# A change to a kernel

A Trainium2 kernel in raw Bass. Each change is traced through the code before it is run; then its result is given, and at the end why.

## The inputs

From the reference program:

~~~python
kernel_name = 'mk_gnn_resnorm_d1_gnn_r8_572336'
_drawn_inputs = setup_inputs
def setup_inputs(seed: int=0):
    np.random.seed(seed)
    _w = jnp.asarray
    def _rec_inputs():
        import jax
        import jax.numpy as jnp
        _gk = jax.random.key(seed)
        x = -0.0005121 + 1.001 * jax.random.normal(jax.random.fold_in(_gk, 1), (12500, 64), jnp.float32)
        src = jax.random.randint(jax.random.fold_in(_gk, 2), (200000,), 0, 12500, jnp.int32)
        dst = jnp.minimum((12500 * jax.random.uniform(jax.random.fold_in(_gk, 3), (200000,)) ** 2.0).astype(jnp.int32), 99999)
        _o = jnp.argsort(dst, stable=True)
        src = src[_o]
        dst = dst[_o]
        edge_attr_64 = -9.77346e-05 + 0.999888 * jax.random.normal(jax.random.fold_in(_gk, 11), (200000, 64), jnp.float32)
        return (x, src, dst, edge_attr_64)
    x, src, dst, edge_attr_64 = _rec_inputs()
    def _L0_gnn_setup():
        import jax, jax.numpy as jnp
        import numpy as np
        N_NODES = 6250
        N_EDGES = 100000
        EDGE_DIM = 64
        HID = 64
        key = jax.random.key(seed)
        ks = jax.random.split(key, 8)
        hidden_atom_emb = jax.random.normal(ks[0], (N_NODES, HID), dtype=jnp.float32)
        edge_emb = jax.random.normal(ks[1], (N_EDGES, EDGE_DIM), dtype=jnp.float32)
        edge_list = jax.random.randint(ks[2], (N_EDGES, 2), 0, N_NODES, dtype=jnp.int64)
        lim1 = float(np.sqrt(6.0 / (EDGE_DIM + HID)))
        W1 = jax.random.uniform(ks[3], (EDGE_DIM, HID), minval=-lim1, maxval=lim1, dtype=jnp.float32)
        b1 = jnp.zeros((HID,), dtype=jnp.float32)
        lim2 = float(np.sqrt(6.0 / (HID + HID)))
        W2 = jax.random.uniform(ks[4], (HID, HID), minval=-lim2, maxval=lim2, dtype=jnp.float32)
        b2 = jnp.zeros((HID,), dtype=jnp.float32)
        lim3 = 1.414 * float(np.sqrt(6.0 / (HID + 1)))
        linear_coef = jax.random.uniform(ks[5], (HID, 1), minval=-lim3, maxval=lim3, dtype=jnp.float32)
        return {'hidden_atom_emb': hidden_atom_emb, 'edge_emb': edge_emb, 'W1': W1, 'b1': b1, 'W2': W2, 'b2': b2, 'linear_coef': linear_coef, 'edge_list': edge_list}
    _L0_gnn_all = _L0_gnn_setup()
    _L0_gnn_in = {k: v for k, v in _L0_gnn_all.items() if k in ('W1', 'b1', 'W2', 'b2', 'linear_coef')}
    del _L0_gnn_all
    return {'x': x, 'src': src, 'dst': dst, 'edge_attr_64': edge_attr_64, 'L0_gnn_W1': _L0_gnn_in['W1'], 'L0_gnn_b1': _L0_gnn_in['b1'], 'L0_gnn_W2': _L0_gnn_in['W2'], 'L0_gnn_b2': _L0_gnn_in['b2'], 'L0_gnn_linear_coef': _L0_gnn_in['linear_coef']}
def setup_inputs(seed=0):
    import zlib
    import numpy as np
    out = dict(_drawn_inputs(seed))
    spreads = {'L0_gnn_b1': (0.0, 0.1), 'L0_gnn_b2': (0.0, 0.1)}
    factors = {}
    for name, (base, spread) in spreads.items():
        noise = np.random.default_rng([zlib.crc32(name.encode()), seed]).standard_normal(out[name].shape)
        drawn = base * np.exp(spread * noise) if base else spread * noise
        out[name] = jnp.asarray(drawn.astype(out[name].dtype))
    for name, factor in factors.items():
        out[name] = (out[name] * factor).astype(out[name].dtype)
    return out
~~~

## The kernel

This version passes the check below. Parts that the changes do not touch are left out, as marked.

~~~python
from contextlib import ExitStack
import concourse.bass as bass
from concourse import mybir
ALU = mybir.AluOpType
ACT = mybir.ActivationFunctionType
AX = mybir.AxisListType
F32 = mybir.dt.float32
BF16 = mybir.dt.bfloat16
I32 = mybir.dt.int32
U32 = mybir.dt.uint32
P = 128
# ... lines 12 to 24 stand in the diff
    E = src.shape[0]
    NG = -(-E // GE)
    EL = E - (NG - 1) * GE
    PL = EL // J
# ... lines 29 to 44 stand in the diff
    rel_dram = nc.dram_tensor("relative_dst", [GT * P, GE], BF16).ap()
    base_dram = nc.dram_tensor("window_bases", [1, GT * P], I32).ap()
# ... lines 47 to 50 left out
    with ExitStack() as ctx:
        def sb(name, shape, dt=F32):
            return ctx.enter_context(nc.sbuf_tensor(name, shape, dt))
        def sem(name):
            return ctx.enter_context(nc.semaphore(name))
        bank = [ctx.enter_context(nc.psum_tensor(f"bank{b}", [P, 512], F32)) for b in range(8)]
# ... lines 57 to 59 left out
        iota_n = sb("iota_n", [P, P])
# ... lines 61 to 63 left out
        ident = sb("ident", [P, P])
        ones_f = sb("ones_f", [P, P])
        ones_b = sb("ones_b", [P, P], BF16)
        earlier = sb("earlier", [P, P])
# ... lines 68 to 71 left out
        W1d = sb("W1d", [P, P])
        W2d = sb("W2d", [P, P])
        b1c = sb("b1c", [P, 1])
        b2f = sb("b2f", [3, J * D])
        b2r = sb("b2r", [3, J * D])
        b2s = sb("b2s", [3, J * D])
# ... lines 78 to 90 stand in the diff
        srcT = sb("srcT", [P, T], I32)
        blkT = sb("blkT", [P, T], I32)
# ... lines 93 to 100 left out
        viol = sb("viol", [P, 8])
# ... lines 102 to 106 left out
        acc = shared[:, 0:NB * ACC].rearrange("p (b f) -> p b f", f=ACC)
        xres = shared[:, NB * ACC:NB * (ACC + D)].rearrange("p (b f) -> p b f", f=D)
        ed = sb("ed", [P, UNROLL, J * D])
# ... lines 110 to 113 left out
        onehot = sb("onehot", [P, 2, GE])
        edT = sb("edT", [P, 2, 2 * P])
        h1 = sb("h1", [P, 2, 2 * P])
        xg = sb("xg", [P, 2, J, D])
# ... lines 118 to 131 stand in the diff
        g_dst = sb("g_dst", [P, 1], I32)
# ... lines 133 to 141 left out
        g_msg = sb("g_msg", [P, ACC])
# ... lines 143 to 148 stand in the diff
        matrices_in = sem("matrices_in")
        memset_done = sem("memset_done")
        src_in = sem("src_in")
        dst_in = sem("dst_in")
# ... lines 153 to 163 left out
        viol_ready = sem("viol_ready")
# ... lines 165 to 168 left out
        zeroed = sem("zeroed")
# ... lines 170 to 175 left out
        edT_ready = sem("edT_ready")
        h1_made = sem("h1_made")
        h1_ready = sem("h1_ready")
# ... lines 179 to 182 left out
        x_ready = sem("x_ready")
        hot_ready = sem("hot_ready")
        rank_made = sem("rank_made")
        slot_ready = sem("slot_ready")
# ... lines 187 to 196 stand in the diff
        pool_event = sem("pool_event")
# ... lines 198 to 202 left out
        g_act = sem("g_act")
# ... lines 204 to 214 stand in the diff
            if not (isinstance(value, int) and value <= 0):
                eng.wait_ge(semaphore, value)
        def uses(s, k):
# ... lines 218 to 258 stand in the diff
            sp.wait_ge(memset_done, 2)
            for idx, tile, done in ((src, src4, src_in), (dst, dst4, dst_in)):
                whole = (GT - 1) * P * GE
                sp.dma_start(tile[:, 0:GT - 1, :], idx[0:whole].rearrange("(t p e) -> p t e", p=P, e=GE)).then_inc(done, 16)
# ... lines 263 to 274 left out
            def step(s, u, i):
                if not real(s):
                    return
                last = isinstance(s, int) and s == NG - 1
                np_ = PL if last else P
                if u == 0:
                    n = min(UNROLL, NG - s) if isinstance(s, int) else UNROLL
                    step.bases = nc.values_load_multi_w_load_instructions(
                        base_row[0:1, bass.ds(s, n)], engines=[mybir.EngineType.SP], min_val=0, max_val=XB)[1]
                late(sp, edT_made, s - UNROLL + 1)
                sp.dma_start(ed[0:np_, u, :], edge[bass.ds(s * GE, np_ * J), :].rearrange("(p j) f -> p (j f)", j=J)).then_inc(ed_in[u], 16)
                late(sp, x_made, s - UNROLL + 1)
                sp.dma_start(win[:, u, :], x[bass.ds(step.bases[u], P), :]).then_inc(win_in[u], 16)
                if u % 2 == 1 or last:
# ... lines 289 to 308 stand in the diff
                    sp.dma_start(sums_dram[c * NB * P // 2:(c + 1) * NB * P // 2, :].rearrange("(p k) f -> p (k f)", p=NB * P // 2 // 49),
                                 xres[0:P, :, :].rearrange("p b f -> p (b f)")[:, 0:49 * ACC]).then_inc(g_zeroed, 16)
                sp.dma_start(sums_dram[NB * P:NB * P + P, :], xres[:, 0:2, :].rearrange("p b f -> p (b f)")[:, 0:ACC]).then_inc(g_zeroed, 16)
                with sp.Fori(0, GN) as i:
                    sp.wait_ge(g_done, i * 16)
                    sp.dma_start(g_ed[0:GP, :], edge[bass.ds(i * GP, GP), :]).then_inc(g_in, 16)
# ... lines 315 to 342 stand in the diff
            def step(s, u, i):
                if isinstance(s, int) and s < 2:
                    return
                v = (u + 2) % UNROLL
                pool.wait_ge(rows_ready, s - 1)
                pool.sem_inc(pool_event, 1)
                for j in range(J):
# ... lines 350 to 358 stand in the diff
                    pool.wait_ge(g_in, i * 48 + 48)
# ... lines 360 to 362 left out
                    nc.gpsimd.indirect_dma_start(out=g_sum[0:GP, :], out_offset=None, in_=sums_dram[:, :],
                                                 in_offset=bass.IndirectOffsetOnAxis(ap=g_src[0:GP, 0:1].bitcast(U32), axis=0)).then_inc(g_gathered, 16)
                    pool.wait_ge(g_dve, i * 9 + 9)
                    pool.sem_inc(pool_event, 1)
# ... lines 367 to 372 stand in the diff
            pe.wait_ge(consts, 1)
            for t in range(GT):
# ... lines 375 to 394 left out
            def step(s, u, i):
                h = u % 2
                h1_, prev = 1 - h, s - 1
# ... lines 398 to 415 left out
                if have:
# ... lines 417 to 419 left out
                    for j in range(J - 1):
                        m = pe.matmul(rank4[:, j + 1:J, :], ones_b[:, :], o[:, j:j + 1, :].to_broadcast([P, J - 1 - j, NBK]),
# ... lines 422 to 430 stand in the diff
                    pe.matmul(psRel[:, :], ones_b[0:1, :], rel_row[0:1, u // 2, h * GE:h * GE + GE],
# ... lines 432 to 465 stand in the diff
                    pe.wait_ge(g_dve, i * 9 + 2)
# ... lines 467 to 478 left out
        def _(act):
# ... lines 480 to 482 left out
            act.dma_start(b2f[:, :].rearrange("p (j f) -> p j f", f=D),
                          b2.rearrange("(a c f) -> a c f", a=1, c=1).to_broadcast([3, J, D])).then_inc(weights_in, 16)
            act.wait_ge(consts, 2)
# ... lines 486 to 491 stand in the diff
            nc.scalar.copy(dst4f[:, :, :], dst4[:, :, :]).then_inc(dst_float, 1)
            for t in range(GT):
                n = min(P, T // J - t * P)
                act.wait_ge(src_turned, t + 1)
                nc.scalar.copy(srcT[:, t * P * J:t * P * J + n * J].rearrange("p (g j) -> p j g", j=J),
# ... lines 497 to 539 stand in the diff
                    act.wait_ge(g_pe, i * 4 + 1)
                    nc.scalar.copy(g_edT[:, 0:GP], psT[0:D, 0:GP]).then_inc(g_act, 1)
                    act.wait_ge(g_pe, i * 4 + 2)
# ... lines 543 to 551 stand in the diff
            def link(ins):
                at[0] += 1
                ins.then_inc(dve_step, 1)
                dve.wait_ge(dve_step, at[0])
            nc.vector.memset(src4[:, :, :], NB * P).then_inc(memset_done, 1)
            nc.vector.memset(dst4[:, :, :], 0).then_inc(memset_done, 1)
            nc.vector.memset(W1d[:, :], 0.0)
# ... lines 559 to 565 stand in the diff
            nc.vector.tensor_copy(iota_b[:, :], iota_n[:, :])
            nc.vector.tensor_scalar(earlier[:, :], iota_n[:, :], part[:, 0:1], None, ALU.is_gt)
            nc.vector.tensor_scalar(later_f[:, :], iota_n[:, :], part[:, 0:1], None, ALU.is_lt)
            nc.vector.tensor_scalar(count_rest[:, :], iota_n[:, :], part[:, 0:1], None, ALU.is_le)
# ... lines 570 to 576 stand in the diff
            nc.vector.scalar_tensor_tensor(out=count_own[:, :], in0=ident[:, :], scalar=BIG, in1=earlier[:, :], op0=ALU.mult, op1=ALU.add)
# ... lines 578 to 623 left out
            dve.wait_ge(counts_made, 1)
# ... lines 625 to 633 stand in the diff
            dve.wait_ge(flag_ready, 1)
# ... lines 635 to 642 left out
            def step(s, u, i):
                h = u % 2
                if isinstance(s, int) and s == 0:
                    make_hot(0, 0)
                if real(s):
                    dve.wait_ge(rank_made, s + 1)
                    late(dve, scattered[u], i * (16 * J))
                    nc.vector.tensor_reduce(slot[:, u, :], psRank[:, 0:J * NBK].rearrange("p (j b) -> p j b", j=J), AX.X, ALU.max).then_inc(slot_ready, 1)
                    dve.wait_ge(rel_spread, s + 1)
                    late(dve, x_made, s - 1)
                    nc.vector.tensor_scalar(onehot[:, h, :], psRel[:, :], part[:, 0:1], None, ALU.is_equal).then_inc(onehot_ready, 1)
                if real(s - 1):
# ... lines 655 to 661 stand in the diff
                if real(s - 1):
                    dve.wait_ge(msg_ready, s)
# ... lines 664 to 689 stand in the diff
                dve.wait_ge(memset_done, 3)
                with dve.Fori(0, GN) as i:
# ... lines 692 to 713 left out
                    nc.vector.tensor_tensor(g_msg[0:GP, :], psSum[0:GP, 0:ACC], g_sum[0:GP, :], ALU.add)
# ... lines 715 to 743 stand in the diff
# ... lines 744 to 757 left out
~~~

## The check

Each version is built for the chip and then run in the instruction-level simulator with its race detector on. The run must end, and the outputs must be finite and agree with the reference within bounds. A version can fail by a data race, a semaphore race, a deadlock, NaN or inf, wrong values, a read of memory that it has not written, or a refusal by the build. The simulator fills memory that was never written with NaN and refuses most reads of bytes that still belong to an earlier tile.

## Change 1, to the kernel above

~~~diff
--- before.py
+++ after.py
@@ -12,13 +12,14 @@
 D = 64
 J = 4
 GE = P * J
-ROW = 68
-ONE, ATT, LOW = D, D + 1, D + 2
+ROW = 66
+ATT, LOW = D, D + 1
 ACC = D + 1
 BIG = float(1 << 18)
 PASSES = 2
-CAP = 9
-FULL = 7
+SHARE = 264
+CAP = (12, 6)
+FULL = (9, 4)
 UNROLL = 4
 def node_sums_kernel(nc, x, src, dst, edge, W1, b1, W2, b2, coef, out):
     N = x.shape[0]
@@ -29,16 +30,18 @@
     NB = -(-N // P)
     NL = N - (NB - 1) * P
     NBK = NB + 1
-    G1 = -(-NG // PASSES // UNROLL) * UNROLL
+    G1 = SHARE
     T = -(-NG * J // 16) * 16
     GT = -(-NG // P)
     GREST = NG - 1 - (GT - 1) * P
-    REGION = CAP * P
-    PART = NB * REGION
-    DUMP = PASSES * PART
+    PART = (0, NB * CAP[0] * P)
+    DUMP = NB * sum(CAP) * P
     ROWS = DUMP + GE
     XB = N - P
     NHI, NLO = 8, 16
+    FB = 7
+    NF = NB // FB
+    assert NF * FB == NB and NF % 2 == 0
     assert EL % J == 0 and NB <= NHI * NLO and ROWS < BIG and GREST >= 0 and D * 2 == P
     assert G1 * J % 16 == 0 and T - NG * J < GE * J and (NG - G1) % UNROLL == 3
     rows_dram = nc.dram_tensor("scattered_rows", [ROWS, ROW], F32).ap()
@@ -78,13 +81,13 @@
         b2h = sb("b2h", [3, J * D], BF16)
         b2p = sb("b2p", [3, J * D], BF16)
         coef_b = sb("coef_b", [P, D])
-        start_i = sb("start_i", [1, NBK], I32)
+        start_i = sb("start_i", [1, PASSES, NBK], I32)
         start_f = sb("start_f", [1, PASSES, NBK])
-        zero = sb("zero", [P, CAP * ROW])
-        src4 = sb("src4", [P, GT, GE], I32)
-        dst4 = sb("dst4", [P, GT, GE], I32)
-        src4f = sb("src4f", [P, GT, GE])
-        dst4f = sb("dst4f", [P, GT, GE])
+        zero = sb("zero", [P, max(FULL) * ROW])
+        index_i = sb("index_i", [P, 2, GT, GE], I32)
+        index_f = sb("index_f", [P, 2, GT, GE])
+        src4, dst4 = index_i[:, 0, :, :], index_i[:, 1, :, :]
+        src4f, dst4f = index_f[:, 0, :, :], index_f[:, 1, :, :]
         base_f = sb("base_f", [P, GT])
         base_i = sb("base_i", [P, GT], I32)
         rel = sb("rel", [P, GT, GE], BF16)
@@ -118,14 +121,14 @@
         weighted = sb("weighted", [P, J, D])
         score = sb("score", [P, 2, J])
         rows = sb("rows", [P, UNROLL, J, ROW])
-        back = sb("back", [P, 2, CAP, ROW])
-        pick = sb("pick", [P, 2, CAP, P])
-        FB = 7
-        den = sb("den", [P, NB, 1])
-        fix = sb("fix", [P, NB, 1])
+        back0 = index_i[:, :, :, :].bitcast(F32).rearrange("p a t e -> p (a t e)")[:, 0:UNROLL * CAP[0] * ROW].rearrange("p (u k f) -> p u k f", u=UNROLL, k=CAP[0])
+        back1 = index_f[:, :, :, :].rearrange("p a t e -> p (a t e)")[:, 0:FB * CAP[1] * ROW].rearrange("p (u k f) -> p u k f", u=FB, k=CAP[1])
+        pick = sb("pick", [P, 2, CAP[0], P])
+        fix = sb("fix", [P, 2, FB, 1])
+        den = sb("den", [P, 2, FB, 1])
         y = sb("y", [P, 2, FB, D])
+        mean = sb("mean", [P, 2, FB, 1])
         sq = sb("sq", [P, 2, FB, D])
-        mean = sb("mean", [P, 2, FB, 1])
         var = sb("var", [P, 2, FB, 1])
         g_ed = sb("g_ed", [P, D])
         g_src = sb("g_src", [P, 1], I32)
@@ -143,6 +146,7 @@
         g_t = sb("g_t", [P, D])
         g_to = sb("g_to", [P, 1], U32)
         psT, psH1, psH2, psRel, psX, psRank, psSum = bank[0], bank[1], bank[2], bank[3], bank[4], bank[5], bank[6]
+        psSums = [bank[6], bank[7]]
         iotas = sem("iotas")
         consts = sem("consts")
         weights_in = sem("weights_in")
@@ -187,10 +191,12 @@
         counted = sem("counted")
         msg_ready = sem("msg_ready")
         weighted_ready = sem("weighted_ready")
+        att_ready = sem("att_ready")
         score_ready = sem("score_ready")
         rows_ready = sem("rows_ready")
         scattered = [sem(f"scattered{u}") for u in range(UNROLL)]
-        back_in = [sem(f"back_in{q}") for q in range(2)]
+        back0_in = [sem(f"back0_in{u}") for u in range(UNROLL)]
+        back1_in = [sem(f"back1_in{k}") for k in range(FB)]
         pick_ready = sem("pick_ready")
         sum_made = sem("sum_made")
         sum_kept = sem("sum_kept")
@@ -204,11 +210,22 @@
         g_dve = sem("g_dve")
         g_done = sem("g_done")
         g_back = sem("g_back")
-        acc_zero = sem("acc_zero")
+        xres_free = sem("xres_free")
         xres_in = sem("xres_in")
-        node_scaled = sem("node_scaled")
+        sums_ready = sem("sums_ready")
+        fixed = sem("fixed")
+        den_ready = sem("den_ready")
+        y_scaled = sem("y_scaled")
+        y_added = sem("y_added")
+        y_summed = sem("y_summed")
+        sq_summed = sem("sq_summed")
+        den_added = sem("den_added")
+        mean_ready = sem("mean_ready")
+        y_centred = sem("y_centred")
+        y_squared = sem("y_squared")
         var_ready = sem("var_ready")
         std_ready = sem("std_ready")
+        rstd_ready = sem("rstd_ready")
         y_ready = sem("y_ready")
         out_done = [sem(f"out_done{q}") for q in range(2)]
         def late(eng, semaphore, value):
@@ -218,41 +235,38 @@
             return s // k
         def real(s):
             return not isinstance(s, int) or 0 <= s < NG
-        FULL_IT = (NG - G1) // UNROLL
         IT1 = G1 // UNROLL
-        def run_steps(eng, step, block):
+        IT2 = (NG - G1) // UNROLL
+        S0 = G1 + UNROLL
+        LAST = NG + 2
+        def run_steps(eng, step, block, lag):
+            def place(s, u, i):
+                k = s - S0 - lag
+                use = i - S0 // UNROLL + (u - lag) // UNROLL
+                if not isinstance(k, int) or 0 <= k < NB:
+                    block(k, (u - lag) % UNROLL, use)
             for u in range(UNROLL):
                 step(u, u, 0)
             with eng.Fori(1, IT1) as i:
                 for u in range(UNROLL):
                     step(i * UNROLL + u, u, i)
-            for u in range(UNROLL):
-                step(G1 + u, u, IT1)
-            for u in range(UNROLL):
-                step(G1 + UNROLL + u, u, IT1 + 1)
-                if u % 2 == 1:
-                    block(u // 2, u // 2, 0, 0)
-            with eng.Fori(1, FULL_IT - 1) as i:
+            for s in range(G1, G1 + 2 * UNROLL):
+                step(s, s % UNROLL, s // UNROLL)
+                place(s, s % UNROLL, s // UNROLL)
+            n = NB // UNROLL
+            with eng.Fori(IT1 + 2, IT1 + 1 + n) as i:
                 for u in range(UNROLL):
-                    step(i * UNROLL + (G1 + UNROLL + u), u, i + (IT1 + 1))
-                    if u % 2 == 1:
-                        block(i * 2 + u // 2, u // 2, i, 0)
-            s0 = G1 + UNROLL * FULL_IT
-            b = 2 * (FULL_IT - 1)
-            for s in range(s0, NG + 2):
+                    step(i * UNROLL + u, u, i)
+                    place(i * UNROLL + u, u, i)
+            s1 = (IT1 + 1 + n) * UNROLL
+            for s in range(s1, s1 + UNROLL):
                 step(s, s % UNROLL, s // UNROLL)
-                if b < NB:
-                    block(b, b % 2, b // 2, 0)
-                    b += 1
-            while b < NB:
-                block(b, b % 2, b // 2, 0)
-                b += 1
-        def run_tail(eng, block):
-            block(0, 0, NB // 2, 1)
-            block(1, 1, NB // 2, 1)
-            with eng.Fori(1, NB // 2) as i:
-                block(i * 2, 0, i + NB // 2, 1)
-                block(i * 2 + 1, 1, i + NB // 2, 1)
+                place(s, s % UNROLL, s // UNROLL)
+            with eng.Fori(s1 // UNROLL + 1, NG // UNROLL) as i:
+                for u in range(UNROLL):
+                    step(i * UNROLL + u, u, i)
+            for s in range(NG // UNROLL * UNROLL, LAST):
+                step(s, s % UNROLL, s // UNROLL)
         block_ = ctx.enter_context(nc.Block())
         @block_.sync
         def _(sp):
@@ -289,20 +303,28 @@
                     e0, n = (s, 1) if last else (s - 1, 2)
                     sp.dma_start(rel_row[0:1, u // 2, 0:n * GE],
                                  rel_dram[bass.ds(e0, n), :].rearrange("g e -> (g e)").rearrange("(a e) -> a e", a=1)).then_inc(rel_in[u // 2], 16)
-            def block(b, q, i, part_):
-                if part_ == 0:
-                    for u in range(UNROLL):
-                        sp.wait_ge(scattered[u], 16 * J * IT1)
-                use = (2 * i + q) if isinstance(i, int) else i * 2 + q
-                late(sp, sum_made, use - 1)
-                r0 = (b * REGION) + part_ * PART
-                sp.dma_start(back[:, q, :, :], rows_dram[bass.ds(r0, REGION), :].rearrange("(p k) f -> p k f", k=CAP)).then_inc(back_in[q], 16)
+            def block(b, u, use):
+                for v in range(UNROLL):
+                    sp.wait_ge(scattered[v], 16 * J * IT1)
+                late(sp, sum_made, b - UNROLL + 1)
+                sp.dma_start(back0[:, u, :, :], rows_dram[bass.ds(b * (CAP[0] * P), CAP[0] * P), :].rearrange("(p k) f -> p k f", k=CAP[0])).then_inc(back0_in[u], 16)
+            def load_nodes():
+                sp.wait_ge(xres_free, 1)
+                sp.dma_start(xres[:, 0:NB - 1, :], x[0:(NB - 1) * P, :].rearrange("(b p) f -> p b f", p=P)).then_inc(xres_in, 16)
+                sp.dma_start(xres[0:NL, NB - 1, :], x[(NB - 1) * P:N, :]).then_inc(xres_in, 16)
             with sp.If(general < 1):
                 sp.wait_ge(iotas, 6)
-                run_steps(sp, step, block)
+                run_steps(sp, step, block, 0)
+                load_nodes()
                 for u in range(UNROLL):
                     sp.wait_ge(scattered[u], 16 * J * len(range(u, NG, UNROLL)))
-                run_tail(sp, block)
+                for k in range(FB):
+                    sp.dma_start(back1[:, k, :, :], rows_dram[PART[1] + k * CAP[1] * P:PART[1] + (k + 1) * CAP[1] * P, :].rearrange("(p k) f -> p k f", k=CAP[1])).then_inc(back1_in[k], 16)
+                with sp.Fori(1, NF) as i:
+                    for k in range(FB):
+                        sp.wait_ge(sum_made, i * FB + (NB + k + 1 - FB))
+                        sp.dma_start(back1[:, k, :, :],
+                                     rows_dram[bass.ds(i * (FB * CAP[1] * P) + (PART[1] + k * CAP[1] * P), CAP[1] * P), :].rearrange("(p k) f -> p k f", k=CAP[1])).then_inc(back1_in[k], 16)
             with sp.Else():
                 sp.wait_ge(memset_done, 3)
                 for c in range(2):
@@ -315,28 +337,15 @@
                     sp.dma_start(g_src[0:GP, :], src[bass.ds(i * GP, GP)].rearrange("(p a) -> p a", a=1)).then_inc(g_in, 16)
                     sp.dma_start(g_dst[0:GP, :], dst[bass.ds(i * GP, GP)].rearrange("(p a) -> p a", a=1)).then_inc(g_in, 16)
                 sp.wait_ge(g_done, GN * 16)
-                sp.wait_ge(acc_zero, 1)
                 sp.dma_start(acc[:, :, :], sums_dram[0:NB * P, :].rearrange("(b p) f -> p b f", p=P)).then_inc(g_back, 16)
-            sp.wait_ge(acc_zero, 2)
-            sp.dma_start(xres[:, 0:NB - 1, :], x[0:(NB - 1) * P, :].rearrange("(b p) f -> p b f", p=P)).then_inc(xres_in, 16)
-            sp.dma_start(xres[0:NL, NB - 1, :], x[(NB - 1) * P:N, :]).then_inc(xres_in, 16)
-            for n in range(NB // FB):
-                sp.wait_ge(y_ready, n + 1)
-                b = n * FB
-                if n < NB // FB - 1:
-                    sp.dma_start(out[b * P:(b + FB) * P, :].rearrange("(b p) f -> p b f", p=P), y[:, n % 2, :, :]).then_inc(out_done[n % 2], 16)
-                else:
-                    sp.dma_start(out[b * P:(b + FB - 1) * P, :].rearrange("(b p) f -> p b f", p=P), y[:, n % 2, 0:FB - 1, :]).then_inc(out_done[n % 2], 16)
-                    sp.dma_start(out[(NB - 1) * P:N, :], y[0:NL, n % 2, FB - 1, :]).then_inc(out_done[n % 2], 16)
-            sp.wait_ge(out_done[0], 16 * (NB // FB // 2))
-            sp.wait_ge(out_done[1], 16 * (NB // FB // 2 + 1))
+                load_nodes()
         @block_.gpsimd
         def _(pool):
             nc.gpsimd.iota(iota_i[:, :], [[1, P]], base=0, channel_multiplier=0).then_inc(iotas, 1)
             nc.gpsimd.iota(part_i[:, :], [[1, 1]], base=0, channel_multiplier=1).then_inc(iotas, 1)
-            nc.gpsimd.iota(start_i[0:1, :], [[REGION, NBK]], base=0, channel_multiplier=0).then_inc(iotas, 1)
+            for c in range(PASSES):
+                nc.gpsimd.iota(start_i[0:1, c, :], [[CAP[c] * P, NBK]], base=PART[c], channel_multiplier=0).then_inc(iotas, 1)
             nc.gpsimd.memset(zero[:, :], 0.0).then_inc(iotas, 1)
-            nc.gpsimd.memset(rows[:, :, :, :], 1.0).then_inc(iotas, 1)
             nc.gpsimd.memset(ed[:, :, :], 0.0).then_inc(iotas, 1)
             pool.wait_ge(flag_ready, 1)
             general = pool.value_load(flag_i[0:1, 0:1], min_val=0, max_val=1)
@@ -350,9 +359,20 @@
                     nc.gpsimd.indirect_dma_start(
                         out=rows_dram[:, :], out_offset=bass.IndirectOffsetOnAxis(ap=slot[:, v, j:j + 1], axis=0),
                         in_=rows[:, v, j, :], in_offset=None).then_inc(scattered[v], 16)
+            def finish_nodes_pool(pool):
+                pool.wait_ge(xres_in, 32)
+                for n in range(NF):
+                    q = n % 2
+                    b = n * FB
+                    pool.wait_ge(den_ready, n + 1)
+                    late(pool, out_done[q], 16 * (n // 2))
+                    nc.gpsimd.tensor_tensor(y[:, q, :, :], acc[:, b:b + FB, 0:D], den[:, q, :, :].to_broadcast([P, FB, D]), ALU.mult).then_inc(y_scaled, 1)
+                    pool.wait_ge(y_scaled, n + 1)
+                    nc.gpsimd.tensor_tensor(y[:, q, :, :], y[:, q, :, :], xres[:, b:b + FB, :], ALU.add).then_inc(y_added, 1)
             with pool.If(general < 1):
                 pool.wait_ge(zeroed, 32 * PASSES)
-                run_steps(pool, step, lambda *a: None)
+                run_steps(pool, step, lambda *a: None, 0)
+                finish_nodes_pool(pool)
             with pool.Else():
                 pool.wait_ge(g_zeroed, 48)
                 with pool.Fori(0, GN) as i:
@@ -367,6 +387,7 @@
                     nc.gpsimd.indirect_dma_start(out=sums_dram[:, :], out_offset=bass.IndirectOffsetOnAxis(ap=g_to[0:GP, 0:1], axis=0),
                                                  in_=g_msg[0:GP, :], in_offset=None).then_inc(g_done, 16)
                 pool.wait_ge(g_done, GN * 16)
+                finish_nodes_pool(pool)
         @block_.tensor
         def _(pe):
             pe.wait_ge(src_float, 1)
@@ -422,9 +443,8 @@
                                       start=False, stop=False, skip_group_check=True)
                     m.then_inc(rank_made, 1)
                     pe.wait_ge(ed_in[u], (i + 1) * 16)
-                    late(pe, edT_ready, s - 1)
                     for a in range(2):
-                        m = pe.transpose(psT[:, h * 256 + a * P:h * 256 + a * P + P], ed[:, u, a * P:a * P + P], ident[:, :])
+                        m = pe.transpose(psT[:, a * P:a * P + P], ed[:, u, a * P:a * P + P], ident[:, :])
                     m.then_inc(edT_made, 1)
                     pe.wait_ge(rel_in[u // 2], (i + 1) * 16)
                     late(pe, onehot_ready, s)
@@ -432,34 +452,48 @@
                               start=True, stop=True).then_inc(rel_spread, 1)
                 if have_prev:
                     pe.wait_ge(h1_ready, s)
-                    late(pe, msg_ready, s - 2)
-                    o = psH2[:, h1_ * 256:h1_ * 256 + 256]
+                    late(pe, msg_ready, s - 1)
+                    o = psH2[:, 0:J * D]
                     pe.matmul(o, ones_b[0:3, :], b2p[:, :], start=True, stop=False)
                     for a in range(2):
                         m = pe.matmul(o[:, a * P:a * P + P], h1[:, h1_, a * P:a * P + P], W2d[:, :], start=False, stop=(a == 1))
                     m.then_inc(h2_made, 1)
                     pe.wait_ge(onehot_ready, s)
                     pe.wait_ge(win_in[(u - 1) % UNROLL], (i + 1) * 16 if u else i * 16)
-                    late(pe, x_ready, s - 2)
+                    late(pe, x_ready, s - 1)
                     for j in range(J):
-                        m = pe.matmul(psX[:, h1_ * 256 + j * D:h1_ * 256 + j * D + D], onehot[:, h1_, j:GE:J],
+                        m = pe.matmul(psX[:, j * D:j * D + D], onehot[:, h1_, j:GE:J],
                                       win[:, (u - 1) % UNROLL, :], start=True, stop=True)
                     m.then_inc(x_made, 1)
                 if have:
                     pe.wait_ge(edT_ready, s + 1)
-                    late(pe, h1_ready, s - 1)
-                    pe.matmul(psH1[:, h * 256:h * 256 + 256], W1d[:, :], edT[:, h, :], start=True, stop=True).then_inc(h1_made, 1)
-            def block(b, q, i, part_):
-                n = i * 2 + q
-                pe.wait_ge(pick_ready, n * CAP + CAP)
-                late(pe, sum_kept, n - 1)
-                for k in range(CAP):
-                    m = pe.matmul(psSum[:, q * P:q * P + ACC], pick[:, q, k, :], back[:, q, k, 0:ACC],
-                                  start=(k == 0), stop=(k == CAP - 1))
+                    late(pe, h1_ready, s)
+                    pe.matmul(psH1[:, 0:2 * P], W1d[:, :], edT[:, h, :], start=True, stop=True).then_inc(h1_made, 1)
+            def block(b, u, use):
+                pe.wait_ge(pick_ready, b + 1)
+                late(pe, sum_kept, b - 1)
+                for k in range(CAP[0]):
+                    m = pe.matmul(psSums[u % 2][:, 0:ACC], pick[:, u % 2, k, :], back0[:, u, k, 0:ACC],
+                                  start=(k == 0), stop=(k == CAP[0] - 1))
                 m.then_inc(sum_made, 1)
+            def tail(i, r):
+                pe.wait_ge(sums_ready, i + (r - 1)) if not (isinstance(i, int) and i + r - 1 <= 0) else None
+                if isinstance(i, int) and i == 0:
+                    pe.wait_ge(sum_kept, NB)
+                for k in range(FB):
+                    h = (r * FB + k) % 2
+                    pe.wait_ge(pick_ready, i * FB + (NB + r * FB + k + 1))
+                    for c in range(CAP[1]):
+                        m = pe.matmul(psSums[r][:, k * ACC:(k + 1) * ACC], pick[:, h, c, :], back1[:, k, c, 0:ACC],
+                                      start=(c == 0), stop=(c == CAP[1] - 1))
+                    m.then_inc(sum_made, 1)
             with pe.If(general < 1):
-                run_steps(pe, step, block)
-                run_tail(pe, block)
+                run_steps(pe, step, block, 1)
+                tail(0, 0)
+                tail(0, 1)
+                with pe.Fori(1, NF // 2) as i:
+                    tail(i * 2, 0)
+                    tail(i * 2, 1)
             with pe.Else():
                 with pe.Fori(0, GN) as i:
                     pe.wait_ge(g_in, i * 48 + 48)
@@ -486,6 +520,16 @@
             for W, tile in ((W1, W1d), (W2, W2d)):
                 act.dma_start(tile[0:D, 0:D], W).then_inc(matrices_in, 16)
                 act.dma_start(tile[D:P, D:P], W).then_inc(matrices_in, 16)
+            act.wait_ge(dst_in, 64)
+            act.wait_ge(iotas, 3 + PASSES)
+            for c in range(PASSES):
+                rest = CAP[c] - FULL[c]
+                act.dma_start(
+                    rows_dram[PART[c]:PART[c] + NB * CAP[c] * P, :].rearrange("(b r) f -> b (r f)", b=NB)[:, FULL[c] * P * ROW:].rearrange("b (p f) -> p b f", p=P),
+                    zero[:, 0:rest * ROW].rearrange("p (a f) -> p a f", a=1).to_broadcast([P, NB, rest * ROW])).then_inc(zeroed, 16)
+                r0 = PART[c] + (NB - 1) * CAP[c] * P
+                act.dma_start(rows_dram[r0:r0 + FULL[c] * P, :].rearrange("(p k) f -> p (k f)", p=P),
+                              zero[:, 0:FULL[c] * ROW]).then_inc(zeroed, 16)
             act.wait_ge(src_in, 48)
             nc.scalar.copy(src4f[:, :, :], src4[:, :, :]).then_inc(src_float, 1)
             act.wait_ge(dst_in, 64)
@@ -497,43 +541,36 @@
                                bank[t][:, :].rearrange("p (j g) -> p j g", j=J)[:, :, 0:n]).then_inc(src_back, 1)
             act.wait_ge(flag_ready, 1)
             general = act.value_load(flag_i[0:1, 0:1], min_val=0, max_val=1)
-            def clear_ends():
-                act.wait_ge(iotas, 4)
-                for c in range(PASSES):
-                    act.dma_start(
-                        rows_dram[c * PART:(c + 1) * PART, :].rearrange("(b r) f -> b (r f)", b=NB)[:, FULL * P * ROW:].rearrange("b (p f) -> p b f", p=P),
-                        zero[:, 0:(CAP - FULL) * ROW].rearrange("p (a f) -> p a f", a=1).to_broadcast([P, NB, (CAP - FULL) * ROW])).then_inc(zeroed, 16)
-                    r0 = c * PART + (NB - 1) * REGION
-                    act.dma_start(rows_dram[r0:r0 + FULL * P, :].rearrange("(p k) f -> p (k f)", p=P),
-                                  zero[:, 0:FULL * ROW]).then_inc(zeroed, 16)
             def step(s, u, i):
                 h = u % 2
                 if real(s):
                     act.wait_ge(edT_made, s + 1)
                     late(act, h1_made, s - 1)
-                    nc.scalar.copy(edT[:, h, :], psT[:, h * 256:h * 256 + 256]).then_inc(edT_ready, 1)
+                    nc.scalar.copy(edT[:, h, :], psT[:, 0:2 * P]).then_inc(edT_ready, 1)
                 if real(s - 1):
                     act.wait_ge(x_made, s)
                     late(act, msg_ready, s - 2)
-                    nc.scalar.copy(xg[:, 1 - h, :, :], psX[:, (1 - h) * 256:(1 - h) * 256 + 256]).then_inc(x_ready, 1)
+                    nc.scalar.copy(xg[:, 1 - h, :, :], psX[:, 0:J * D]).then_inc(x_ready, 1)
                 if real(s - 2):
                     v = (u + 2) % UNROLL
                     act.wait_ge(score_ready, s - 1)
                     nc.scalar.copy(rows[:, v, :, LOW], low_f[:, bass.ds((s - 2) * J, J)])
-                    nc.scalar.activation(rows[:, v, :, ATT], score[:, h, :], ACT.Exp).then_inc(rows_ready, 1)
+                    nc.scalar.activation(rows[:, v, :, ATT], score[:, h, :], ACT.Exp).then_inc(att_ready, 1)
                 if real(s):
                     act.wait_ge(h1_made, s + 1)
                     late(act, h2_made, s - 1)
-                    nc.scalar.activation(h1[:, h, :], psH1[:, h * 256:h * 256 + 256], ACT.Tanh, bias=b1c[:, 0:1]).then_inc(h1_ready, 1)
-            def block(b, q, i, part_):
-                if part_ == 0:
-                    act.wait_ge(sum_made, i * 2 + q + 1)
-                    nc.scalar.copy(acc[:, bass.ds(b, 1), :], psSum[:, q * P:q * P + ACC]).then_inc(sum_kept, 1)
+                    nc.scalar.activation(h1[:, h, :], psH1[:, 0:2 * P], ACT.Tanh, bias=b1c[:, 0:1]).then_inc(h1_ready, 1)
+                if real(s - 2):
+                    act.wait_ge(att_ready, s - 1)
+                    for j in range(J):
+                        m = nc.scalar.mul(rows[:, v, j, 0:D], rows[:, v, j, 0:D], rows[:, v, j, ATT:ATT + 1])
+                    m.then_inc(rows_ready, 1)
+            def block(b, u, use):
+                act.wait_ge(sum_made, b + 1)
+                nc.scalar.copy(acc[:, bass.ds(b, 1), :], psSums[u % 2][:, 0:ACC]).then_inc(sum_kept, 1)
             with act.If(general < 1):
-                clear_ends()
                 act.wait_ge(weights_in, 16 * 4)
-                act.wait_ge(iotas, 6)
-                run_steps(act, step, block)
+                run_steps(act, step, block, 2)
             with act.Else():
                 act.wait_ge(weights_in, 16 * 4)
                 with act.Fori(0, GN) as i:
@@ -543,9 +580,21 @@
                     nc.scalar.activation(g_h1[:, 0:GP], psH1[0:D, 0:GP], ACT.Tanh, bias=b1c[0:D, 0:1]).then_inc(g_act, 1)
                     act.wait_ge(g_dve, i * 9 + 7)
                     nc.scalar.activation(g_n[0:GP, 2:3], g_n[0:GP, 1:2], ACT.Exp).then_inc(g_act, 1)
-            for n in range(NB // FB):
+            for n in range(NF):
+                q = n % 2
+                act.wait_ge(y_centred, n + 1)
+                nc.scalar.activation(sq[:, q, :, :], y[:, q, :, :], ACT.Square).then_inc(y_squared, 1)
                 act.wait_ge(var_ready, n + 1)
-                nc.scalar.activation(var[:, n % 2, :, :], var[:, n % 2, :, :], ACT.Sqrt).then_inc(std_ready, 1)
+                nc.scalar.activation(var[:, q, :, :], var[:, q, :, :], ACT.Sqrt).then_inc(std_ready, 1)
+                act.wait_ge(y_ready, n + 1)
+                b = n * FB
+                if n < NF - 1:
+                    act.dma_start(out[b * P:(b + FB) * P, :].rearrange("(b p) f -> p b f", p=P), y[:, q, :, :]).then_inc(out_done[q], 16)
+                else:
+                    act.dma_start(out[b * P:(b + FB - 1) * P, :].rearrange("(b p) f -> p b f", p=P), y[:, q, 0:FB - 1, :]).then_inc(out_done[q], 16)
+                    act.dma_start(out[(NB - 1) * P:N, :], y[0:NL, q, FB - 1, :]).then_inc(out_done[q], 16)
+            act.wait_ge(out_done[0], 16 * (NF // 2))
+            act.wait_ge(out_done[1], 16 * (NF // 2 + 1))
         @block_.vector
         def _(dve):
             at = [0]
@@ -559,7 +608,7 @@
             nc.vector.memset(W2d[:, :], 0.0)
             nc.vector.memset(ones_f[:, :], 1.0)
             nc.vector.memset(ones_b[:, :], 1.0)
-            dve.wait_ge(iotas, 3)
+            dve.wait_ge(iotas, 2 + PASSES)
             nc.vector.tensor_copy(iota_n[:, :], iota_i[:, :])
             link(nc.vector.tensor_copy(part[:, :], part_i[:, :]))
             nc.vector.tensor_scalar(ident[:, :], iota_n[:, :], part[:, 0:1], None, ALU.is_equal).then_inc(consts, 1)
@@ -570,7 +619,7 @@
             nc.vector.tensor_scalar(digit_i[:, 0:1], part_i[:, :], 3, None, ALU.logical_shift_right)
             nc.vector.tensor_scalar(digit_i[:, 1:2], part_i[:, :], NHI - 1, None, ALU.bitwise_and)
             for c in range(PASSES):
-                nc.vector.tensor_scalar(start_f[0:1, c, :], start_i[0:1, :], float(c * PART) - BIG, None, ALU.add)
+                nc.vector.tensor_scalar(start_f[0:1, c, :], start_i[0:1, c, :], -BIG, None, ALU.add)
             link(nc.vector.memset(maskt[:, :], 0.0))
             nc.vector.memset(start_f[0:1, 0, NB:NBK], float(DUMP) - BIG)
             nc.vector.memset(start_f[0:1, 1, NB:NBK], float(DUMP) - BIG)
@@ -625,9 +674,11 @@
             counts = bank[5][:, 0:PASSES * NHI * NLO].rearrange("p (c b) -> p c b", c=PASSES)[:, :, 0:NB]
             nc.vector.tensor_reduce(viol[:, 0:2], counts, AX.X, ALU.max)
             link(nc.vector.tensor_reduce(viol[:, 2:4], counts[:, :, 0:NB - 1], AX.X, ALU.min))
-            nc.vector.tensor_scalar(viol[:, 0:2], viol[:, 0:2], float(REGION), None, ALU.is_gt)
             nc.vector.memset(viol[:, 6:8], 0.0)
-            nc.vector.tensor_scalar(viol[:, 2:4], viol[:, 2:4], float(FULL * P), None, ALU.is_lt).then_inc(viol_ready, 1)
+            for c in range(PASSES):
+                nc.vector.tensor_scalar(viol[:, c:c + 1], viol[:, c:c + 1], float(CAP[c] * P), None, ALU.is_gt)
+                m = nc.vector.tensor_scalar(viol[:, 2 + c:3 + c], viol[:, 2 + c:3 + c], float(FULL[c] * P), None, ALU.is_lt)
+            m.then_inc(viol_ready, 1)
             dve.wait_ge(viol_made, 1)
             link(nc.vector.tensor_reduce(viol[:, 0:1], bank[6][:, 0:8], AX.X, ALU.max))
             nc.vector.tensor_scalar(flag_i[0:1, 0:1], viol[0:1, 0:1], 0.0, None, ALU.is_gt).then_inc(flag_ready, 1)
@@ -655,7 +706,7 @@
                     v = (u - 1) % UNROLL
                     dve.wait_ge(h2_made, s)
                     dve.wait_ge(x_ready, s)
-                    nc.vector.tensor_tensor(rows[:, v, :, 0:D], psH2[:, (1 - h) * 256:(1 - h) * 256 + 256].rearrange("p (j f) -> p j f", j=J),
+                    nc.vector.tensor_tensor(rows[:, v, :, 0:D], psH2[:, 0:J * D].rearrange("p (j f) -> p j f", j=J),
                                             xg[:, 1 - h, :, :], ALU.mult).then_inc(msg_ready, 1)
                 if real(s + 1) and not (isinstance(s, int) and s + 1 == NG):
                     make_hot(s + 1, u + 1)
@@ -664,26 +715,74 @@
                     late(dve, score_ready, s - 1)
                     nc.vector.tensor_tensor(weighted[:, :, :], rows[:, v, :, 0:D], coef_j, ALU.mult).then_inc(weighted_ready, 1)
                     dve.wait_ge(weighted_ready, s)
-                    late(dve, rows_ready, s - 2)
+                    late(dve, att_ready, s - 2)
                     nc.vector.tensor_reduce(score[:, 1 - h, :], weighted[:, :, :], AX.X, ALU.add).then_inc(score_ready, 1)
-            def block(b, q, i, part_):
-                n = i * 2 + q
-                dve.wait_ge(back_in[q], (i + 1) * 16)
-                late(dve, sum_made, n - 1)
-                for k in range(CAP):
-                    nc.vector.tensor_scalar(pick[:, q, k, :], iota_n[:, :], back[:, q, k, LOW:LOW + 1], back[:, q, k, ATT:ATT + 1],
-                                            ALU.is_equal, ALU.mult).then_inc(pick_ready, 1)
-                if part_ == 1:
-                    dve.wait_ge(sum_made, n + 1)
-                    nc.vector.tensor_tensor(acc[:, bass.ds(b, 1), :], acc[:, bass.ds(b, 1), :],
-                                            psSum[:, q * P:q * P + ACC].rearrange("p (a f) -> p a f", a=1), ALU.add).then_inc(sum_kept, 1)
+            def picks(q, cap, low):
+                return nc.vector.tensor_tensor(pick[:, q, 0:cap, :], iota_n[:, :].rearrange("p (a n) -> p a n", a=1).to_broadcast([P, cap, P]),
+                                               low.to_broadcast([P, cap, P]), ALU.is_equal)
+            def block(b, u, use):
+                dve.wait_ge(back0_in[u], use * 16 + 16)
+                late(dve, sum_made, b - 1)
+                picks(u % 2, CAP[0], back0[:, u, :, LOW:LOW + 1]).then_inc(pick_ready, 1)
+            def tail(i, r):
+                n = i + r
+                for k in range(FB):
+                    h = (r * FB + k) % 2
+                    dve.wait_ge(back1_in[k], (n + 1) * 16)
+                    dve.wait_ge(sum_made, i * FB + (NB + r * FB + k - 1))
+                    picks(h, CAP[1], back1[:, k, :, LOW:LOW + 1]).then_inc(pick_ready, 1)
+                    if k == 3:
+                        finish_second(i, r)
+                    if k == 5:
+                        finish_third(i, r)
+                dve.wait_ge(sum_made, i * FB + (NB + r * FB + FB))
+                b = i * FB + r * FB
+                nc.vector.tensor_tensor(acc[:, bass.ds(b, FB), :], acc[:, bass.ds(b, FB), :],
+                                        psSums[r][:, 0:FB * ACC].rearrange("p (b f) -> p b f", b=FB), ALU.add).then_inc(sums_ready, 1)
+                finish_first(i, r)
+            def finish_first(i, r):
+                n = i + r
+                b = n * FB
+                dve.wait_ge(sums_ready, n + 1)
+                late(dve, y_scaled, n - 1)
+                nc.vector.tensor_scalar(fix[:, r, :, :], acc[:, bass.ds(b, FB), D:D + 1], 0.0, None, ALU.is_le).then_inc(fixed, 1)
+                dve.wait_ge(fixed, n + 1)
+                nc.vector.tensor_tensor(fix[:, r, :, :], acc[:, bass.ds(b, FB), D:D + 1], fix[:, r, :, :], ALU.add).then_inc(den_added, 1)
+                dve.wait_ge(den_added, n + 1)
+                nc.vector.reciprocal(den[:, r, :, :], fix[:, r, :, :]).then_inc(den_ready, 1)
+            def finish_second(i, r):
+                q = 1 - r
+                n = i + (r - 1)
+                if isinstance(n, int) and n < 0:
+                    return
+                dve.wait_ge(y_added, n + 1)
+                nc.vector.tensor_reduce(mean[:, q, :, 0], y[:, q, :, :], AX.X, ALU.add).then_inc(y_summed, 1)
+                dve.wait_ge(y_summed, n + 1)
+                nc.vector.tensor_scalar(mean[:, q, :, :], mean[:, q, :, :], 1.0 / D, None, ALU.mult).then_inc(mean_ready, 1)
+                dve.wait_ge(mean_ready, n + 1)
+                nc.vector.tensor_tensor(y[:, q, :, :], y[:, q, :, :], mean[:, q, :, :].to_broadcast([P, FB, D]), ALU.subtract).then_inc(y_centred, 1)
+            def finish_third(i, r):
+                q = 1 - r
+                n = i + (r - 1)
+                if isinstance(n, int) and n < 0:
+                    return
+                dve.wait_ge(y_squared, n + 1)
+                nc.vector.tensor_reduce(var[:, q, :, 0], sq[:, q, :, :], AX.X, ALU.add).then_inc(sq_summed, 1)
+                dve.wait_ge(sq_summed, n + 1)
+                nc.vector.tensor_scalar(var[:, q, :, :], var[:, q, :, :], 1.0 / D, 1e-5, ALU.mult, ALU.add).then_inc(var_ready, 1)
+                dve.wait_ge(std_ready, n + 1)
+                nc.vector.reciprocal(var[:, q, :, :], var[:, q, :, :]).then_inc(rstd_ready, 1)
+                dve.wait_ge(rstd_ready, n + 1)
+                nc.vector.tensor_tensor(y[:, q, :, :], y[:, q, :, :], var[:, q, :, :].to_broadcast([P, FB, D]), ALU.mult).then_inc(y_ready, 1)
             with dve.If(general < 1):
-                dve.wait_ge(iotas, 6)
-                run_steps(dve, step, block)
+                nc.vector.memset(xres[:, NB - 1, :], 0.0).then_inc(xres_free, 1)
+                run_steps(dve, step, block, 0)
                 dve.wait_ge(sum_kept, NB)
-                run_tail(dve, block)
-                dve.wait_ge(sum_kept, 2 * NB)
-                nc.vector.memset(xres[:, NB - 1, :], 0.0).then_inc(acc_zero, 2)
+                tail(0, 0)
+                tail(0, 1)
+                with dve.Fori(1, NF // 2) as i:
+                    tail(i * 2, 0)
+                    tail(i * 2, 1)
             with dve.Else():
                 link2 = nc.vector.memset(shared[:, 0:NB * (ACC + D)], 0.0)
                 link2.then_inc(memset_done, 1)
@@ -715,29 +814,16 @@
                     dve.drain()
                     nc.vector.scalar_tensor_tensor(out=g_to[0:GP, :], in0=g_n[0:GP, 3:4], scalar=g_n[0:GP, 0:1], in1=g_srcf[0:GP, :], op0=ALU.mult, op1=ALU.add).then_inc(g_dve, 1)
                 dve.wait_ge(g_done, GN * 16)
-                nc.vector.memset(xres[:, NB - 1, :], 0.0).then_inc(acc_zero, 2)
+                nc.vector.memset(xres[:, NB - 1, :], 0.0).then_inc(xres_free, 1)
                 dve.wait_ge(g_back, 16)
-            base = at[0]
-            link(nc.vector.tensor_scalar(fix[:, :, :], acc[:, :, D:D + 1], 0.0, None, ALU.is_le))
-            link(nc.vector.tensor_tensor(den[:, :, :], acc[:, :, D:D + 1], fix[:, :, :], ALU.add))
-            link(nc.vector.reciprocal(den[:, :, :], den[:, :, :]))
-            dve.wait_ge(xres_in, 32)
-            for n in range(NB // FB):
-                q = n % 2
-                b = n * FB
-                if n >= 2:
-                    dve.wait_ge(out_done[q], 16 * (n // 2))
-                link(nc.vector.tensor_tensor(y[:, q, :, :], acc[:, b:b + FB, 0:D], den[:, b:b + FB, :].to_broadcast([P, FB, D]), ALU.mult))
-                link(nc.vector.tensor_tensor(y[:, q, :, :], y[:, q, :, :], xres[:, b:b + FB, :], ALU.add))
-                link(nc.vector.tensor_reduce(mean[:, q, :, 0], y[:, q, :, :], AX.X, ALU.add))
-                link(nc.vector.tensor_scalar(mean[:, q, :, :], mean[:, q, :, :], 1.0 / D, None, ALU.mult))
-                link(nc.vector.tensor_tensor(y[:, q, :, :], y[:, q, :, :], mean[:, q, :, :].to_broadcast([P, FB, D]), ALU.subtract))
-                link(nc.vector.tensor_tensor(sq[:, q, :, :], y[:, q, :, :], y[:, q, :, :], ALU.mult))
-                link(nc.vector.tensor_reduce(var[:, q, :, 0], sq[:, q, :, :], AX.X, ALU.add))
-                nc.vector.tensor_scalar(var[:, q, :, :], var[:, q, :, :], 1.0 / D, 1e-5, ALU.mult, ALU.add).then_inc(var_ready, 1)
-                dve.wait_ge(std_ready, n + 1)
-                link(nc.vector.reciprocal(var[:, q, :, :], var[:, q, :, :]))
-                nc.vector.tensor_tensor(y[:, q, :, :], y[:, q, :, :], var[:, q, :, :].to_broadcast([P, FB, D]), ALU.mult).then_inc(y_ready, 1)
+                nc.vector.engine_nop().then_inc(sums_ready, NF)
+                for i in range(0, NF, 2):
+                    for r in range(2):
+                        finish_first(i, r)
+                        finish_second(i, r)
+                        finish_third(i, r)
+            finish_second(NF, 0)
+            finish_third(NF, 0)
 _INS = ["x", "src", "dst", "edge_attr_64", "L0_gnn_W1", "L0_gnn_b1", "L0_gnn_W2", "L0_gnn_b2", "L0_gnn_linear_coef"]
 def kernel(**inputs):
     import numpy as _np
~~~

### Trace

1. Hunks in order.
- Constants: ROW 66, ATT 64, LOW 65, SHARE 264, CAP (12, 6), FULL (9, 4); PART, DUMP, NF.
- Buffers: `start_i` per pass; `back0` aliases `index_i`, `back1` aliases `index_f`; `fix`, `den` two slots; `psSums` banks 6 and 7; new semaphores.
- `run_steps`: new loop split and `lag`; `run_tail` removed.
- SP: `back0`/`back1` loads, `load_nodes`; stores removed.
- Pool: two iotas, `rows` memset removed, `finish_nodes_pool`.
- PE: `psT`, `psH1`, `psH2`, `psX` single-buffered; new `block`, `tail`.
- ACT: zero DMAs moved up, `mul` by attention, Square, stores.
- DVE: iota wait, `viol`, `picks`, `tail`, `finish_*`, early `xres` memset.

2. Sizes. NG=391, NB=98, NL=84, GT=4, IT1=66, S0=268, NF=14. ROWS=98·18·128+512=226304 < 262144; 127%4=3; 1056%16=0. `back0` needs 4·12·66=3168 of 4096 words, `back1` 2772 of 4096, `zero` has 594. `pick` grows 3 KiB, `back` frees 4.8 KiB.

3. Which branch? `src` is uniform. Pass 0 has 135168 edges, 1384±37 per block, inside [1152, 1536]. Pass 1 has 64832 edges, 664±26, inside [512, 768]. Each cap is about four deviations away, so the fast path is expected. The `viol` edits are in-place, one column each, after `link`.

4. Unwritten bytes? `rows[..., 0:D]` comes from DVE, columns 64 and 65 from ACT, so all 66 are written without the memset. `iotas` still totals 2+2+1+1=6: DVE waits 4 (`start_i`), ACT 5 (`zero`), SP 6 (`ed`). The dropped `iotas, 6` waits on ACT and DVE guarded the removed memset. Four zero DMAs give 64 = `32 * PASSES`. They cover each block's rows beyond FULL and the whole last block; the minimum count covers the rest. A zero row has LOW 0 and picks node 0, but adds 0 to message and to ATT, which is column 64 of `0:ACC`.

5. Loop coverage. Steps: 0..3, 4..263, static 264..271, `Fori(68, 91)` 272..363, static 364..367, `Fori(92, 97)` 368..387, static 388..392. With lag 2, k runs 0..1, 2..93, 94..97; with lag 0, 0..3, 4..95, 96..97. At s=272, u=0, lag 2: k=2, slot 2, use 68−67−1=0. Slot is k%4 and use is k//4 throughout.

6. Single PSUM buffers. Does the transpose at step s overwrite `psT` with the `edT_ready` wait removed? PE step s−1 ends with `pe.wait_ge(edT_ready, s + 1)`, value s there, which is the copy of group s−1. `psH1`: `late(pe, h1_ready, s)` is the Tanh of group s−1. `psH2` and `psX` for group s−1 need group s−2 read: counts s−1, as written. Those counts come from step s−1 of DVE and ACT, whose waits reach only PE step s−1, so there is no cycle.

7. The new `mul`. It reads ATT after `act.wait_ge(att_ready, s - 1)`, the Exp of group s−2. It overwrites `rows[:, v, j, 0:D]`, which DVE wrote and read; `score_ready >= s-1` follows `weighted_ready`, which follows `msg_ready`. `rows_ready` rides on the last `mul` and Pool waits s−1. The Trainium skill, "PSUM — Partial Sum Buffer", gives ScalarE's queue as strict FIFO; the four `mul`s touch disjoint j. `score[:, 1-h]` is reused after `att_ready >= s-2`, the Exp of group s−3. Slot v is rewritten after `late(dve, scattered[u], i*64)` one step earlier.

8. Pass-0 blocks. SP waits `scattered[v] >= 4224`. Can later scatters fill that count? Group 264+v scatters only after DVE waited for 66·64 on the same semaphore, so no. For b=4, slot 0: SP waits `sum_made >= 1`; DVE waits `back0_in[0] >= 32` and `sum_made >= 3` (`pick[0]` of block 2); PE waits `pick_ready >= 5` and `sum_kept >= 3` (bank 6 of block 2); ACT waits `sum_made >= 5`. DVE at step s needs PE block b−2, placed after PE step s−1, which needs ACT block b−4 from step s−2. Every wait points backwards.

9. Aliases. `back0` is first written at step 268, after `flag`-dependent branches and thousands of scatters; the printed readers of `src4`/`dst4` are the setup copies. `back1` is written after all scatters (98, 98, 98, 97 groups). The remaining readers of `src4f`/`dst4f`, any other use of bank 7, and other views of `shared` are in lines left out.

10. Tail. With n=i+r and m=7n+k, h=m%2 because i is even, and 98 is even, so parity continues from pass 0. For n=1, k=0: SP waits `sum_made >= 99` (block m=0 has released `back1[0]`); DVE waits `back1_in[0] >= 32` and `sum_made >= 104`, which frees `pick[1]` of m=5; PE waits `pick_ready >= 106`. For n=2 PE waits `sums_ready >= 1` before bank 6; n=0 and 1 wait `sum_kept >= 98`. The last add waits 84+98+7+7=196=2·98. Seven groups take 455 of 512 columns. Each `start` clears bits, not data, and the earlier group has finished, so sums survive. DVE reads a bank only after all seven, while PE writes the other; the add has one PSUM input.

11. Finish chain, batch n. `fix`, `den` follow `sums_ready >= n+1` and `y_scaled >= n-1`, the latter implying the reciprocal of n−2 finished. Pool touches SBUF only, waits `xres_in 32`, `den_ready`, `out_done[q] >= 16*(n//2)`, and `y_scaled` between its two ops. `mean[q]` is rewritten after `y_added`, which follows the store of n−2. `sq[q]` is rewritten after ACT's `var_ready` wait of n−2. Each read-after-write on DVE has its own wait. `finish_second(i, r)` handles n−1 in slot 1−r; `finish_second(14, 0)` gives batch 13, slot 1. `out_done[0]` gets 7 stores (112), `out_done[1]` 6+2 (128), matching both waits. DVE's mid-tail waits need Pool n−1 and ACT n−1, which need only DVE work already issued.

12. `xres`. The memset of block 97 precedes `xres[0:NL, 97]` through `xres_free`; partitions 84..127 stay 0. There `acc` is 0, `den` is 1, variance is 1e-5, all finite. `acc` and `xres` are disjoint ranges. In the untaken branch `engine_nop().then_inc(sums_ready, NF)` must still build; on this the Trainium skill does not say.

13. Values. Sum of att·msg over sum of att is what the old `pick` weighting formed, now scaled before the scatter in fp32.

14. Weighing. No printed line yields a certain fault. The riskiest new access is the transpose into the single `psT`, closed by `pe.wait_ge(edT_ready, s + 1)` of the previous step; next is the aliased `back1` reload, closed by the `sum_made` wait. Possible faults lie in unseen lines (`shared`, bank 7) or in a build refusal over registers or `engine_nop`. The version is expected to pass.

Verdict before the run: it passes the check (chance of passing: 66 in 100).

### Result

The version passed the check.

## Why change 1 passed

A near version failed with a data race:

~~~text
PsumBankConflict: PSUM bank conflict (core 0): PE WRITE(bank2) and the earlier DVE READ(bank2) both use PSUM bank 2, partitions 0-31, and nothing orders them: the earlier instruction is DVE instruction #2532 and engine PE is only synchronized with DVE instructions through #2530.
Prior Instruction I-5020 : DVE TensorTensor wait:S[x_ready]>=390 out=[dt.float32@rows_set+264:[[1056, 128], [66, 4], [1, 64]]] in=[dt.float32@bank2_set+256:[[512, 128], [1, 256]], dt.float32@xg_set+256:[[512, 128], [1, 256]]] op=AluOpType.mult  update:S[msg_ready]++1
[cut]
~~~

From that version to this one (the hunks that bear on the fault; 4 others are left out):

~~~diff
--- before.py
+++ after.py
@@ -454,6 +453,6 @@
                 if have_prev:
                     pe.wait_ge(h1_ready, s)
-                    late(pe, msg_ready, s - 2)
-                    o = psH2[:, h1_ * 256:h1_ * 256 + 256]
+                    late(pe, msg_ready, s - 1)
+                    o = psH2[:, 0:J * D]
                     pe.matmul(o, ones_b[0:3, :], b2p[:, :], start=True, stop=False)
                     for a in range(2):
@@ -708,5 +707,5 @@
                     dve.wait_ge(h2_made, s)
                     dve.wait_ge(x_ready, s)
-                    nc.vector.tensor_tensor(rows[:, v, :, 0:D], psH2[:, (1 - h) * 256:(1 - h) * 256 + 256].rearrange("p (j f) -> p j f", j=J),
+                    nc.vector.tensor_tensor(rows[:, v, :, 0:D], psH2[:, 0:J * D].rearrange("p (j f) -> p j f", j=J),
                                             xg[:, 1 - h, :, :], ALU.mult).then_inc(msg_ready, 1)
                 if real(s + 1) and not (isinstance(s, int) and s + 1 == NG):
~~~

The deciding rule comes from the Trainium skill, "PSUM — Partial Sum Buffer": two engines on one bank and quadrant collide even at disjoint columns. The message applies the same rule. The exposed place is `psH2`, bank 2, in the last steps.

I-5020 waits `x_ready>=390`, so it is the DVE multiply of step 390 (group 389). It reads columns from 256 and raises `msg_ready` to 390. The PE write is cut from the message; it is likely a step-391 matmul into columns 0:256. There the near version's `late(pe, msg_ready, s - 2)` waits for 389 only. The passing `late(pe, msg_ready, s - 1)` waits for 390, the increment of that very read.

The same `s - 2` wait stood in the original kernel. There G1=196, and block 96 followed step 390, so `pe.wait_ge(pick_ready, n * CAP + CAP)` put PE behind later DVE instructions before step 391. The new `run_steps` places no block after step 367, which removes that cover. In earlier steps a wait on `hot_ready` likely covers the read, since `make_hot(s + 1, u + 1)` follows it; PE's side is left out. A chip run of either version is not run.

The trace in hindsight. Step 6 decided it: `psH2` for group s−1 needs count s−1, which is 390 at step 391. It gave no bank rule and missed that the moved blocks had removed the old cover. Step 14 ranked `psT` as riskiest, while the near run failed on `psH2`.

Step 9 says "thousands of scatters"; 264·4 = 1056 scatter DMAs precede that load.

Step 3 assumed binning by `src` from left-out lines; steps 9 and 12 rested on unseen users of the aliases, bank 7 and `shared`. The pass settles the build doubts (registers, `engine_nop`) and shows no simulator fault on the branch taken, which the result does not name.

To carry over. When a change moves interleaved work out of a loop's last steps, check each PSUM bank used in two column halves: the writer needs a wait that covers the latest read of the bank, and the removed waits may have supplied it.
